# A change to a kernel

A Trainium2 kernel in Tile. Each change is traced through the code before it is run; then its result is given, and at the end why.

## The inputs

From the reference program:

~~~python
kernel_name = 'mk_adaln_d2_jaxref_r8_2ca892'
~~~

The reference program's inputs, by name, type and shape:

~~~text
L0_attn_x: float32 [2, 2048, 128]
L0_attn_Wq: float32 [128, 128]
L0_attn_Wk: float32 [128, 128]
L0_attn_Wv: float32 [128, 128]
L0_attn_Wo: float32 [128, 128]
L0_attn_alpha_raw: float32 [1, 16, 1, 1]
L0_attn_beta_raw: float32 [1, 16, 1, 1]
L0_ffn_Wqkv: float32 [6, 128, 3072]
L0_ffn_q_scale: float32 [6, 64]
L0_ffn_k_scale: float32 [6, 64]
L0_ffn_Wo: float32 [6, 1024, 128]
L0_ffn_ln_g: float32 [6, 128]
L0_ffn_ln_b: float32 [6, 128]
L0_ffn_W1: float32 [6, 128, 682]
L0_ffn_b1: float32 [6, 682]
L0_ffn_W2: float32 [6, 341, 128]
L0_ffn_b2: float32 [6, 128]
L0_c: float32 [2, 128]
L0_wmod: float32 [128, 768]
L1_attn_ln1_w: float32 [128]
L1_attn_ln1_b: float32 [128]
L1_attn_q_w: float32 [64, 128]
L1_attn_q_b: float32 [64]
L1_attn_k_w: float32 [64, 128]
L1_attn_k_b: float32 [64]
L1_attn_v_w: float32 [128, 128]
L1_attn_v_b: float32 [128]
L1_attn_o_w: float32 [128, 128]
L1_attn_o_b: float32 [128]
L1_attn_ln2_w: float32 [128]
L1_attn_ln2_b: float32 [128]
L1_attn_f1_w: float32 [512, 128]
L1_attn_f1_b: float32 [512]
L1_attn_f2_w: float32 [128, 512]
L1_attn_f2_b: float32 [128]
L1_ffn_wqkv: float32 [2, 128, 1536]
L1_ffn_q_scale: float32 [2, 64]
L1_ffn_k_scale: float32 [2, 64]
L1_ffn_wo: float32 [2, 512, 128]
L1_ffn_ln_g: float32 [2, 128]
L1_ffn_ln_b: float32 [2, 128]
L1_ffn_w1: float32 [2, 128, 682]
L1_ffn_b1: float32 [2, 682]
L1_ffn_w2: float32 [2, 341, 128]
L1_ffn_b2: float32 [2, 128]
L1_c: float32 [2, 128]
L1_wmod: float32 [128, 768]
~~~

## The kernel

This version passes the check below. Parts that the changes do not touch are left out, as marked.

~~~python
import math
from contextlib import ExitStack, contextmanager
import numpy as np
import concourse.bass as bass
import concourse.tile as tile
from concourse import mybir
from concourse.masks import make_identity
from concourse._compat import with_exitstack
F32 = mybir.dt.float32
BF16 = mybir.dt.bfloat16
I32 = mybir.dt.int32
AF = mybir.ActivationFunctionType
ALU = mybir.AluOpType
AX = mybir.AxisListType
B, N, D = 2, 2048, 128
T = B * N
NBLK = N // 512
NTILE = N // 128
# ... lines 19 to 25 left out
FFN0 = ("L0", 16, 32, 6)
FFN1 = ("L1", 8, 64, 2)
def shape_constants():
# ... lines 29 to 31 left out
    pos = np.arange(N, dtype=np.float32)
# ... lines 33 to 41 left out
    for pre, _, w, _ in (FFN0, FFN1):
# ... lines 43 to 49 left out
        first = ok & ~((np.arange(128)[:, None] < w) & (j < w))
        c[f"{pre}_mask"] = np.stack([np.where(first, 0.0, NEG), np.where(ok, 0.0, NEG)], 1)
    i = (np.arange(128) % 64)[:, None]
    c["mask_chunk"] = np.where(np.arange(64)[None, :] <= i, 0.0, NEG)
    hd = np.arange(128)
    c["headsel"] = (hd[:, None] // 8 == np.arange(16)[None, :]) * 1.0
    c["tri"] = (hd[:, None] <= hd[None, :]) * 1.0
    return {k: np.ascontiguousarray(v, dtype=np.float32) for k, v in c.items()}
@with_exitstack
def tile_kernel(ctx: ExitStack, tc: tile.TileContext, a: dict, out: bass.AP):
    nc = tc.nc
    DRAM = bass.MemoryType.DRAM
# ... lines 62 to 67 stand in the diff
    def banks(name):
        with tc.tile_pool(name=name, bufs=2, space=PSUM) as p:
            cur[0] = p
            yield p
    def ps(tag, shape=(128, 512)):
        return cur[0].tile(list(shape), F32, tag=tag, name=f"ps_{tag}")
    def load(name, shape, pool=const, view=None):
        t = pool.tile(list(shape), F32, tag=f"c_{name}", name=f"c_{name}")
        nc.sync.dma_start(t, a[name] if view is None else view)
        return t
    def bc(ap, shape):
        return ap.to_broadcast(list(shape))
    ident = const.tile([128, 128], F32, name="ident")
    make_identity(nc, ident)
    ones = const.tile([128, 128], F32, name="ones")
    nc.vector.memset(ones, 1.0)
    onesm = const.tile([128, 128], F32, name="onesm")
    nc.vector.memset(onesm, 1.0 / 128.0)
    nhalf = const.tile([128, 1], F32, name="nhalf")
    nc.vector.memset(nhalf, -0.5)
    identb = const.tile([128, 128], BF16, name="identb")
    nc.vector.tensor_copy(identb, ident)
    cen = const.tile([128, 128], F32, name="cen")
    nc.vector.tensor_tensor(cen, ident, onesm, ALU.subtract)
    xD = dram.tile([128, T], F32, name="xD")
    def load_x(blk, pool):
        t = pool.tile([128, 512], F32, name="xb")
        nc.sync.dma_start(t, xD[:, blk * 512:(blk + 1) * 512])
        return t
    def store_x(blk, t):
        nc.sync.dma_start(xD[:, blk * 512:(blk + 1) * 512], t)
    def modulation(pre):
        m = keep.tile([128, 6, 2], F32, name=f"{pre}_m")
        with tc.tile_pool(name=f"{pre}_modp", bufs=1) as mp, banks(f"{pre}_psm"):
# ... lines 102 to 104 left out
            nc.scalar.activation(e, c, AF.Exp, scale=-1.0)
            nc.vector.tensor_scalar(e, e, 1.0, None, ALU.add)
# ... lines 107 to 109 left out
            pm = ps("A")
            for k in range(6):
                nc.tensor.matmul(
                    pm[:, 2 * k:2 * k + 2], lhsT=w[:, k * 128:(k + 1) * 128], rhs=s,
                    start=True, stop=True,
                )
            nc.vector.tensor_copy(m.rearrange("p k b -> p (k b)"), pm[:, 0:12])
# ... lines 117 to 128 left out
    def normed(h, pool):
        mu = ps("A")
        nc.tensor.matmul(mu, lhsT=onesm, rhs=h, start=True, stop=True)
        xc = pool.tile([128, 512], F32, name="ln_xc")
        nc.vector.tensor_tensor(xc, h, mu, ALU.subtract)
        sq = pool.tile([128, 512], F32, name="ln_sq")
        nc.scalar.activation(sq, xc, AF.Square)
        vp = ps("T")
        for j in range(4):
            nc.tensor.matmul(
                vp[:, j:j + 1], lhsT=sq[:, j * 128:(j + 1) * 128], rhs=onesm[:, 0:1],
                start=True, stop=True,
            )
        ve = pool.tile([128, 4], F32, name="ln_ve")
        nc.vector.tensor_scalar(ve, vp[:, 0:4], 1e-5, None, ALU.add)
        rt = pool.tile([128, 4], F32, name="ln_rt")
        nc.gpsimd.tensor_tensor(rt, ve, bc(nhalf, (128, 4)), ALU.pow)
        rp = ps("A")
        for j in range(4):
            nc.tensor.matmul(
                rp[:, j * 128:(j + 1) * 128], lhsT=bc(rt[:, j:j + 1], (128, 128)), rhs=ident,
# ... lines 150 to 152 left out
        nc.vector.tensor_tensor(xn, xc, rp, ALU.mult)
        return xn
    def rsqrt_quick(scr, n, pool):
# ... lines 156 to 158 left out
        nc.vector.tensor_scalar(
            y.bitcast(I32), xm.bitcast(I32), -0.5, RSQ_SEED, ALU.mult, ALU.add
        )
        nc.vector.tensor_tensor(p, xm, y, ALU.mult)
        hs_ = pool.tile([128, n], F32, name="rq_h")
        nc.vector.tensor_tensor(hs_, p, y, ALU.mult)
        nc.vector.tensor_tensor(h, p, y, ALU.mult)
        nc.vector.scalar_tensor_tensor(p, h, RSQ_A[0], hs_, ALU.add, ALU.mult)
        for c in RSQ_A[1:3]:
            nc.vector.scalar_tensor_tensor(p, p, c, hs_, ALU.add, ALU.mult)
        r = pool.tile([128, n], F32, name="rq_y", bufs=2)
        nc.vector.scalar_tensor_tensor(r, p, RSQ_A[3], y, ALU.add, ALU.mult)
        return r
    def l0_attention(m):
        cp = ctx2.enter_context(tc.tile_pool(name="a_c", bufs=1))
        wT = load("L0_attn_wT", (128, 3, 128), cp)
        woT = load("L0_attn_WoT", (128, 128), cp)
        headsel = load("headsel", (128, 16), cp)
        cmask = load("mask_chunk", (128, 64), cp)
        na = load("L0_attn_a8", (128, 1), cp)
        be = cp.tile([128, 128], F32, name="be")
        nc.sync.dma_start(be, a["L0_attn_b8"].partition_broadcast(128))
        for v, k in ((na, -0.5), (be, 2.0)):
            nc.scalar.activation(v, v, AF.Exp, scale=-1.0)
            nc.vector.tensor_scalar(v, v, 1.0, None, ALU.add)
            nc.vector.reciprocal(v, v)
# ... lines 185 to 194 stand in the diff
        nc.vector.tensor_scalar(wo10, woT, 0.1 * math.sqrt(8.0), None, ALU.mult)
        wkv = cp.tile([128, 2, 128], F32, name="wkv")
        nc.vector.tensor_copy(wkv[:, 0], wT[:, 1, :])
        nc.vector.tensor_tensor(wkv[:, 1], wT[:, 2, :], be, ALU.mult)
        hp = ctx2.enter_context(tc.tile_pool(name="a_h", bufs=1))
        ctx2.enter_context(tc.manual_schedule())
# ... lines 201 to 208 stand in the diff
        kr = hp.tile([128, 8, 512], F32, tag="kr", name="kr")
        with tc.tile_pool(name="a_p", bufs=2) as wp, tc.tile_pool(
            name="a_psP", bufs=2, space=PSUM
# ... lines 212 to 221 stand in the diff
                xn = P["xn", g] = wp.tile([128, 8, D], F32, name="xn")
                nc.gpsimd.tensor_tensor(xn, xt, bc(mu.unsqueeze(2), (128, 8, D)), ALU.subtract)
                sq = wp.tile([128, 8, D], F32, name="sq", bufs=1)
                nc.scalar.activation(sq, xn, AF.Square)
                ve = wp.tile([128, 8], F32, name="ve")
                nc.vector.tensor_reduce(ve, sq, AX.X, ALU.add)
                nc.vector.tensor_scalar(ve, ve, 1.0 / 128.0, 1e-5, ALU.mult, ALU.add)
                rt = wp.tile([128, 8], F32, name="rt")
                nc.gpsimd.tensor_tensor(rt, ve, bc(nhalf, (128, 8)), ALU.pow)
                nc.gpsimd.tensor_tensor(xn, xn, bc(rt.unsqueeze(2), (128, 8, D)), ALU.mult)
            def dims_first(blk):
                b = blk // NBLK
                ts_ = []
                for nm in ("xt", "xn"):
                    pt = pp.tile([128, 512], F32, tag="T", name="ps_x", bufs=3)
                    for c in range(4):
                        nc.tensor.transpose(
                            pt[:, c * 128:(c + 1) * 128],
                            P[nm, blk // 2][:, 4 * (blk % 2) + c, :], ident,
                        )
                    ts_.append(pt)
                xb = wp.tile([128, 512], F32, name="xb")
                nc.scalar.copy(xb, ts_[0])
                store_x(blk, xb)
                nc.scalar.activation(
                    hT[:, blk * 512:(blk + 1) * 512], ts_[1], AF.Identity,
                    bias=m[:, 0, b:b + 1], scale=m[:, 1, b:b + 1],
                )
            def project(blk):
                n0 = blk * 512
                pk = pp.tile([128, 4, 2, 128], F32, tag="K", name="ps_k")
                for c in range(4):
                    nc.tensor.matmul(
                        pk[:, c].rearrange("p s f -> p (s f)"),
                        lhsT=hT[:, n0 + c * 128:n0 + (c + 1) * 128],
                        rhs=wkv.rearrange("p s f -> p (s f)"), start=True, stop=True,
                    )
                pq = pp.tile([128, 512], F32, tag="T", name="ps_q", bufs=3)
                nc.tensor.matmul(
                    pq, lhsT=wT[:, 0, :], rhs=hT[:, n0:n0 + 512], start=True, stop=True
                )
                ksq = wp.tile([128, 4, 128], F32, name="ksq")
                nc.scalar.activation(ksq, pk[:, :, 0, :], AF.Square)
                nc.scalar.copy(vt[:, 4 * blk:4 * blk + 4, :], pk[:, :, 1, :])
                nc.scalar.mul(qT[:, n0:n0 + 512], pq, 1.0 / math.sqrt(8.0))
                ss = pp.tile([128, 4, 64], F32, tag="R", name="ps_r", bufs=1)
                nc.vector.tensor_reduce(
                    ss[:, 0], ksq.rearrange("p c (h d) -> p (c h) d", d=8), AX.X, ALU.add
                )
                rk = rsqrt_quick([ss[:, k] for k in range(4)], 64, wp)
                kn = P["kn", blk] = wp.tile([128, 4, 128], F32, name="kn")
                for c in range(4):
                    v = lambda t: t.rearrange("p (h d) -> p h d", d=8)
                    nc.vector.scalar_tensor_tensor(
                        v(kn[:, c]), v(pk[:, c, 0]), RSQ_C,
                        bc(rk[:, 16 * c:16 * c + 16].unsqueeze(2), (128, 16, 8)),
                        ALU.mult, ALU.mult,
                    )
            def keys(blk):
                sl = slice(blk * 512, (blk + 1) * 512)
                pt = pp.tile([128, 512], F32, tag="T", name="ps_kt", bufs=3)
                kn = P.pop(("kn", blk))
                for c in range(4):
                    nc.tensor.transpose(pt[:, c * 128:(c + 1) * 128], kn[:, c], ident)
                nc.scalar.copy(kT[:, sl], pt)
                nc.sync.dma_start(kdr[:, sl], kT[:, sl])
                v = kdr[0:16, sl]
                nc.sync.dma_start(
# ... lines 290 to 305 stand in the diff
        po = psS.tile([128, 2, 2, 2, 128], F32, name="ps_o")
        psZ = ExitStack()
        zp = psZ.enter_context(tc.tile_pool(name="a_psZ", bufs=1, space=PSUM))
        def bank(name):
            return psT.tile([128, 512], F32, tag="T", name=f"ps_{name}")
        def regroup():
            kv = kr.rearrange("p d (c t) -> p t c d", t=64)
            for lo in (48, 32, 16, 0):
                (nc.scalar.copy if lo % 32 else nc.gpsimd.tensor_copy)(
# ... lines 315 to 321 stand in the diff
        nc.vector.tensor_copy(z, zi)
        zks = zp.tile([128, 2, 4, 8, 8], F32, name="zks")
        def step(t):
            full = (128, 8, 8, 8)
            kt = bc(kd[:, t].unsqueeze(2), full)
            four = zks[:, t // 4 % 2]
            zk = four[:, t % 4]
            tm = wk.tile([128, 8, 8, 8], F32, name="tm")
            nc.vector.tensor_tensor(tm, z, kt, ALU.mult)
            nc.vector.tensor_reduce(zk, tm, AX.X, ALU.add)
            up = wk.tile([128, 8, 8, 8], F32, name="up")
            nc.vector.tensor_tensor(up, bc(zk.unsqueeze(3), full), kt, ALU.mult)
            flat = lambda v: v.rearrange("p c r e -> p (c r e)")
            nc.vector.scalar_tensor_tensor(
                flat(z), flat(up), na[:, 0:1], flat(z), ALU.mult, ALU.add
            )
            if t % 4 == 0:
                nc.scalar.copy(
                    wr[:, :, :, t:t + 4], four.rearrange("p t c r -> p r c t")
                )
        vbd = []
        for i in range(2):
            v = wk.tile([128, 2, 8, 72], F32, name=f"vbd{i}", bufs=1)
            nc.gpsimd.memset(v, 0.0)
            vbd.append(v)
        order = [16 * b + j for j in range(16) for b in range(B)]
        NT = len(order)
        L = [dict() for _ in order]
        def spread(i):
            t0 = 128 * order[i]
            kx = L[i]["kx"] = wk.tile([128, 2, 8, 64], F32, name="kx")
            nc.gpsimd.tensor_tensor(
                kx,
                bc(kT[:, t0:t0 + 128].rearrange("p (c j) -> p c j", c=2).unsqueeze(2),
                   (128, 2, 8, 64)),
                bc(sel8.unsqueeze(1).unsqueeze(3), (128, 2, 8, 64)), ALU.mult,
            )
        def scores(i):
            t0 = 128 * order[i]
            kx = L[i].pop("kx")
            sp = L[i]["s"] = psS.tile([128, 1024], F32, name="ps_s")
            for q in range(2):
                nc.tensor.matmul(
                    sp[:, 512 * q:512 * q + 512], lhsT=identb,
                    rhs=maskb.rearrange("p h k -> p (h k)"), start=True, stop=False,
                )
            for c in range(2):
                for q in range(2):
                    nc.tensor.matmul(
                        sp[64 * c:64 * c + 64, 512 * q:512 * q + 512],
                        lhsT=qT[64 * q:64 * q + 64, t0 + 64 * c:t0 + 64 * c + 64],
                        rhs=kx[64 * q:64 * q + 64, c].rearrange("p h j -> p (h j)"),
                        start=False, stop=True,
                    )
        def shifted(i):
            v = L[i].pop("s").rearrange("p (q h k) -> p h q k", q=2, h=8)
            mx = wk.tile([128, 8, 2], F32, name="mx")
            nc.vector.tensor_reduce(mx, v, AX.X, ALU.max)
            sm = L[i]["p"] = wk.tile([128, 8, 2, 64], F32, name="sm", bufs=3)
            nc.vector.tensor_tensor(sm, v, bc(mx.unsqueeze(3), (128, 8, 2, 64)), ALU.subtract)
            nc.scalar.activation(sm, sm, AF.Exp)
        def weights(i):
            sm = L[i]["p"]
            rs = wk.tile([128, 8, 2], F32, name="rs")
            nc.vector.tensor_reduce(rs, sm, AX.X, ALU.add)
            nc.vector.reciprocal(rs, rs)
            nc.gpsimd.tensor_tensor(sm, sm, bc(rs.unsqueeze(3), (128, 8, 2, 64)), ALU.mult)
        def keys_first(i):
            sm = L[i].pop("p")
            pT = L[i]["pT"] = wk.tile([128, 8, 128], F32, name="pT")
            for g in range(2):
                pt = bank("pT")
                for j in range(4):
                    nc.tensor.transpose(
                        pt[:, j * 128:(j + 1) * 128],
                        sm[:, 4 * g + j].rearrange("p q k -> p (q k)"), ident,
                    )
                nc.scalar.copy(pT[:, 4 * g:4 * g + 4].rearrange("p h i -> p (h i)"), pt)
        def values(i):
            t0 = 128 * order[i]
            for c in range(2):
                for q in range(2):
                    nc.tensor.matmul(
                        po[64 * q:64 * q + 64, q, 1, i % 2, 64 * c:64 * c + 64],
                        lhsT=hT[:, t0 + 64 * c:t0 + 64 * c + 64],
                        rhs=wT[:, 2, 64 * q:64 * q + 64], start=True, stop=True,
                    )
            for q in range(2):
                qs = slice(64 * q, 64 * q + 64)
                nc.scalar.copy(
# ... lines 412 to 442 stand in the diff
                for j in range(4):
                    nc.tensor.transpose(
                        p[:, 128 * j:128 * j + 128],
                        wr[:, r + j, 2 * cp_:2 * cp_ + 2, :].rearrange("p c t -> p (c t)"), ident,
                    )
                nc.scalar.copy(
                    E["wt"][:, :, cp_, :, r:r + 4],
                    p.rearrange("p (r h g) -> p g h r", r=4, h=16),
# ... lines 451 to 513 stand in the diff
                nc.sync.dma_start(
                    bass.AP(v.tensor, v.offset, [[8 * 512, 16], [64, 8], [1, 64]]),
                    zs[:, e].rearrange("p c r -> p (c r)"),
                )
        todo = [lambda t=t: step(t) for t in reversed(range(64))]
        todo.append(products_done)
# ... lines 520 to 562 stand in the diff
        HPG = 512 // (2 * W)
        NO = 128 // (2 * W)
        assert H == 2 * HPG and H == 8 * NO
        INNER = H * DH
# ... lines 567 to 574 stand in the diff
        nc.sync.dma_start(sc[:, 1, :], a[f"{pre}_sck"])
        back = load(f"{pre}_back", (128, 1), hsp)
        cos = load("cos", (128, NTILE, DH), hsp)
        sin = load("sin", (128, NTILE, DH), hsp)
        maskb = hsp.tile([128, 2, HPG, 2 * W], BF16, name="maskb")
        qsc = hsp.tile([128, 2, depth, DH], F32, name="qsc")
        for s, nm in ((0, "q_scale"), (1, "k_scale")):
            nc.sync.dma_start(
                qsc[:, s].rearrange("p l d -> p (l d)"),
                a[f"{pre}_ffn_{nm}"].rearrange("l d -> (l d)").partition_broadcast(128),
            )
        vec = hsp.tile([128, depth, 9], F32, name="vec")
        nc.sync.dma_start(vec, a[f"{pre}_ffn_vec"])
        with banks(f"{pre}_psl"), tc.tile_pool(name=f"{pre}_ln", bufs=2) as wp:
            mask = load(f"{pre}_mask", (128, 2, 2 * W), wp)
            for r in range(2):
# ... lines 591 to 597 stand in the diff
                    nc.vector.tensor_scalar(
                        hs[0][lo:lo + 64, b, n0 + sh:n0 + sh + 512], xn[lo:lo + 64, :],
                        m[lo:lo + 64, 4, b:b + 1], m[lo:lo + 64, 3, b:b + 1],
                        ALU.mult, ALU.add,
                    )
        pipe = ctx2.enter_context(ExitStack())
        wpool = pipe.enter_context(tc.tile_pool(name=f"{pre}_w", bufs=2))
        wk = pipe.enter_context(tc.tile_pool(name=f"{pre}_k", bufs=1))
        psA = pipe.enter_context(tc.tile_pool(name=f"{pre}_psA", bufs=2, space=PSUM))
        psT = pipe.enter_context(tc.tile_pool(name=f"{pre}_psT", bufs=4, space=PSUM))
        def wide(name):
            return psA.tile([128, 1024], F32, tag="A", name=f"ps_{name}")
        def bank(name):
            return psT.tile([128, 512], F32, tag="T", name=f"ps_{name}")
        wts = {}
        def load_proj(l, u):
            w = wpool.tile([128, 1024], F32, tag="wp", name="wp", bufs=4)
# ... lines 615 to 622 left out
        def load_ff(l):
            w1 = wk.tile([128, 2 * HID], F32, name="w1")
# ... lines 625 to 631 left out
        def fold_ff(l):
            w1 = wts[l, "raw"]
            cg = wk.tile([128, 128], F32, name="cg")
            nc.vector.tensor_scalar(cg, cen, vec[:, l, 6:7], None, ALU.mult)
            wf = wpool.tile([128, 2 * HID], F32, name="wf")
            for lo, hi in ((0, 512), (512, 2 * HID)):
                p = bank("wf")
                nc.tensor.matmul(p[:, 0:hi - lo], lhsT=cg, rhs=w1[:, lo:hi], start=True, stop=True)
                nc.scalar.copy(wf[:, lo:hi], p[:, 0:hi - lo])
            c0 = wpool.tile([128, 6], F32, name="c0")
            p = bank("c0")
# ... lines 643 to 674 left out
        tiles = [(l, b, t) for l in range(depth) for t in range(NTILE) for b in range(B)]
# ... lines 676 to 678 left out
        def project(i, u):
# ... lines 680 to 686 left out
            sq = wk.tile([128, 1024], F32, name="sq", bufs=2)
# ... lines 688 to 772 left out
        def scores(i):
            l, b, t = tiles[i]
            qT, kT = st[i].pop("q"), st[i].pop("k")
            sp = wide("s")
            for q in range(2):
                nc.tensor.matmul(
                    sp[:, 512 * q:512 * q + 512], lhsT=identb,
                    rhs=maskb[:, 0 if t == 0 else 1].rearrange("p h k -> p (h k)"),
                    start=True, stop=False,
                )
            for cc in range(HPG):
                for q in range(2):
                    for w in range(NW):
                        c0 = 512 * q + 2 * W * cc
                        nc.tensor.matmul(
                            sp[W * w:W * w + W, c0:c0 + 2 * W],
                            lhsT=qT[64 * q:64 * q + 64, cc, W * w:W * w + W],
                            rhs=kT[64 * q:64 * q + 64, cc, W * w:W * w + 2 * W],
                            start=False, stop=(cc == HPG - 1),
                        )
            v = lambda x: x.rearrange("p (h k) -> p h k", k=2 * W)
            mx = wk.tile([128, H], F32, name="mx")
            nc.vector.tensor_reduce(mx, v(sp), AX.X, ALU.max)
            sm = wk.tile([128, 1024], F32, name="sm", bufs=2)
            nc.vector.tensor_tensor(
                v(sm), v(sp), bc(mx.unsqueeze(2), (128, H, 2 * W)), ALU.subtract
            )
            st[i]["p"] = sm
# ... lines 801 to 810 left out
        def keys_first_(i):
            sm = st[i].pop("p")
            pT = wk.tile([128, 2, 4, 128], F32, name="pT")
# ... lines 814 to 820 left out
        def mix(i):
            pT, v2 = st[i].pop("pT"), st[i].pop("v")
            po = [bank("o") for _ in range(NO)]
            on = wk.tile([128, NO, 4, 128], F32, name="on")
            for c in range(4):
                for s in range(NO):
                    kp = slice(2 * W * s, 2 * W * (s + 1))
                    for q in range(2):
                        co = 128 * c + 64 * q
                        for w in range(NW):
                            nc.tensor.matmul(
                                po[s][W * w:W * w + W, co:co + 64],
                                lhsT=pT[kp, q, c, W * w:W * w + W],
                                rhs=v2[kp, w, co:co + 64], start=True, stop=True,
                            )
            for s in range(NO):
                nc.scalar.copy(on[:, s].rearrange("p c i -> p (c i)"), po[s])
            st[i]["on"] = on
# ... lines 839 to 847 left out
        def project_out(i):
            l, b, t = tiles[i]
            oT = st[i].pop("o")
            py = bank("y")
# ... lines 852 to 858 left out
        def add_out(i):
            l, b, t = tiles[i]
            py = st[i].pop("y")
# ... lines 862 to 868 left out
        def feed_forward(l, b, blk):
            n0 = blk * 512
            x = hs[1][:, b, n0:n0 + 512]
            S = {}
            def centre():
                p = bank("c")
                nc.tensor.matmul(p, lhsT=cen, rhs=x, start=True, stop=True)
                S["sq"] = wk.tile([128, 512], F32, name="fsq")
                nc.scalar.activation(S["sq"], p, AF.Square)
            def variance():
                p = bank("var")
                for j in range(4):
                    nc.tensor.matmul(
                        p[:, j:j + 1], lhsT=S["sq"][:, j * 128:(j + 1) * 128], rhs=onesm[:, 0:1],
                        start=True, stop=True,
                    )
                ve = wk.tile([128, 4], F32, name="fve")
                nc.vector.tensor_scalar(ve, p[:, 0:4], 1e-5, None, ALU.add)
                S["rt"] = wk.tile([128, 4], F32, name="frt")
                nc.gpsimd.tensor_tensor(S["rt"], ve, bc(nhalf, (128, 4)), ALU.pow)
            def scale():
                p = bank("r")
                for j in range(4):
                    nc.tensor.matmul(
                        p[:, j * 128:(j + 1) * 128], lhsT=bc(S["rt"][:, j:j + 1], (128, 128)),
                        rhs=ident, start=True, stop=True,
                    )
                S["x"] = wk.tile([128, 512], F32, name="fx")
                nc.vector.tensor_tensor(S["x"], x, p, ALU.mult)
# ... lines 898 to 990 left out
        with tc.tile_pool(name=f"{pre}_end", bufs=2) as wp:
            for blk in range(T // 512):
                b, n0 = blk // NBLK, (blk % NBLK) * 512
                xb = load_x(blk, wp)
                for lo, sh in ((0, 0), (64, 1)):
                    xs = xb[lo:lo + 64, :]
# ... lines 997 to 1001 left out
    def l1_attention(m):
        ctx2.enter_context(banks("ps_l"))
        cp = ctx2.enter_context(tc.tile_pool(name="l_c", bufs=1))
# ... lines 1005 to 1013 left out
        wp = ctx2.enter_context(tc.tile_pool(name="l_w", bufs=2))
        for b in range(B):
            kv = wp.tile([64, 256], F32, name="kv")
            nc.vector.memset(kv, 0.0)
            for bk in range(NBLK):
                h = wp.tile([128, 512], F32, name="h")
                blk = b * NBLK + bk
                xb = load_x(blk, wp)
# ... lines 1022 to 1040 left out
                qT, kT = qk
                aT = wp.tile([128, 512], F32, name="aT")
                for c in range(4):
                    cs = slice(128 * c, 128 * c + 128)
                    pk = ps("T")
                    nc.tensor.transpose(pk[:, 0:64], kT[:, cs], ident[0:64, 0:64])
                    nc.tensor.matmul(pk[:, 128:256], lhsT=xn[:, cs], rhs=qkw[:, 128:256],
                                     start=True, stop=True)
                    kt = wp.tile([128, 64], F32, name="kt")
                    nc.scalar.copy(kt, pk[:, 0:64])
                    vt = wp.tile([128, 128], F32, name="vt")
                    nc.vector.tensor_tensor(vt, pk[:, 128:256], vb, ALU.add)
                    pa = ps("A")
                    nc.tensor.matmul(pa[:, 0:128], lhsT=kT[:, cs], rhs=qT[:, cs], start=True, stop=True)
                    am = wp.tile([128, 128], F32, name="am")
                    nc.vector.tensor_tensor(am, pa[:, 0:128], tri, ALU.mult)
                    pn = ps("O")
                    for j, lh in enumerate((vt, ones)):
                        js = slice(128 * j, 128 * j + 128)
                        nc.tensor.matmul(pn[:, js], lhsT=lh, rhs=am, start=True, stop=False)
                        nc.tensor.matmul(pn[:, js], lhsT=kv[:, js], rhs=qT[:, cs], start=False, stop=True)
                    de = wp.tile([128, 128], F32, name="de")
                    nc.vector.tensor_scalar(de, pn[:, 128:256], 1e-6, None, ALU.add)
# ... lines 1064 to 1066 left out
                    nc.tensor.matmul(pkv[0:64, 0:128], lhsT=kt, rhs=vt, start=True, stop=True)
                    nc.tensor.matmul(pkv[0:64, 128:256], lhsT=kt, rhs=ones, start=True, stop=True)
                    kvn = wp.tile([64, 256], F32, name="kv")
                    nc.vector.tensor_tensor(kvn, kv, pkv[0:64, 0:256], ALU.add)
                    kv = kvn
                py = ps("A")
                nc.tensor.matmul(py, lhsT=owT, rhs=aT, start=True, stop=True)
                x1 = wp.tile([128, 512], F32, name="x1")
                nc.vector.scalar_tensor_tensor(x1, py, vec[:, 2:3], h, ALU.add, ALU.add)
                xn = normed(x1, wp)
                nc.vector.tensor_scalar(xn, xn, vec[:, 3:4], vec[:, 4:5], ALU.mult, ALU.add)
                gs = []
                for c in range(4):
                    pf = ps("S")
                    nc.tensor.matmul(pf, lhsT=f1T[:, 128 * c:128 * c + 128], rhs=xn, start=True, stop=True)
                    g = wp.tile([128, 512], F32, name=f"g{c}")
                    nc.scalar.activation(g, pf, AF.Gelu, bias=vec[:, 6 + c:7 + c])
                    gs.append(g)
                py = ps("O")
                for c in range(4):
                    nc.tensor.matmul(py, lhsT=f2T[:, c, :], rhs=gs[c], start=(c == 0), stop=(c == 3))
                h2 = wp.tile([128, 512], F32, name="h2")
                nc.vector.scalar_tensor_tensor(h2, py, vec[:, 5:6], x1, ALU.add, ALU.add)
                nc.vector.scalar_tensor_tensor(xb, h2, m[:, 2, b:b + 1], xb, ALU.mult, ALU.add)
# ... lines 1091 to 1099 stand in the diff
        with ExitStack() as ctx2:
            part()
    with tc.tile_pool(name="xout", bufs=2) as xo, banks("ps_out"):
        for g in range(T // 512):
            pt = ps("T")
            xb = load_x(g, xo)
            for c in range(4):
                nc.tensor.transpose(
                    pt[:, c * 128:(c + 1) * 128], xb[:, c * 128:(c + 1) * 128], ident
                )
            o = xo.tile([128, 4, D], F32, name="o")
            nc.scalar.copy(o.rearrange("p c d -> p (c d)"), pt)
# ... lines 1112 to 1114 left out
def laid_out(i):
    d = {"x": i["L0_attn_x"].reshape(T, D)}
    d["L0_attn_wT"] = np.stack([i["L0_attn_Wq"].T, i["L0_attn_Wk"].T, i["L0_attn_Wv"].T], 1)
    d["L0_attn_WoT"] = i["L0_attn_Wo"].T
    d["L0_attn_a8"] = np.repeat(i["L0_attn_alpha_raw"].reshape(16), 8)[:, None]
    d["L0_attn_b8"] = np.repeat(i["L0_attn_beta_raw"].reshape(16), 8)
    for pre in ("L0", "L1"):
        d[f"{pre}_cT"] = i[f"{pre}_c"].T
# ... lines 1123 to 1133 left out
        for s in range(2):
            for c, sz in enumerate(HSZ):
                o = HID * s + 128 * c
                vec[:sz, :, 3 * s + c] = b1[:, o:o + sz].T
        for c, n in ((6, "ln_g"), (7, "ln_b"), (8, "b2")):
            vec[:, :, c] = get(n).T
        d[f"{pre}_ffn_vec"] = vec
    d["L1_attn_qkvT"] = np.concatenate([i[f"L1_attn_{n}_w"].T for n in "qkv"], 1)
    d["L1_attn_oT"] = i["L1_attn_o_w"].T
    d["L1_attn_f1T"] = i["L1_attn_f1_w"].T
    d["L1_attn_f2T"] = i["L1_attn_f2_w"].T.reshape(4, 128, 128).transpose(1, 0, 2)
    names = ("ln1_w", "ln1_b", "o_b", "ln2_w", "ln2_b", "f2_b")
    d["L1_attn_vec"] = np.concatenate(
        [np.stack([i[f"L1_attn_{n}"] for n in names], 1), i["L1_attn_f1_b"].reshape(4, 128).T], 1
# ... lines 1148 to 1169 left out
~~~

## The check

Each version is built for the chip and then run in the instruction-level simulator with its race detector on. The run must end, and the outputs must be finite and agree with the reference within bounds. A version can fail by a data race, a semaphore race, a deadlock, NaN or inf, wrong values, a read of memory that it has not written, or a refusal by the build. The simulator fills memory that was never written with NaN and refuses most reads of bytes that still belong to an earlier tile. Tile gives a tile its slot at its first write; tiles of one tag take their slots in the order in which the code first writes them, while other ready work may be reordered; a deadlock over slots is found when the kernel is built.

## Change 1, to the kernel above

~~~diff
--- before.py
+++ after.py
@@ -62,6 +62,7 @@
     PSUM = bass.MemoryType.PSUM
     const = ctx.enter_context(tc.tile_pool(name="const", bufs=1))
     keep = ctx.enter_context(tc.tile_pool(name="keep", bufs=1))
+    states = ctx.enter_context(tc.tile_pool(name="states", bufs=1))
     dram = ctx.enter_context(tc.tile_pool(name="dram", bufs=1, space=DRAM))
     cur = [None]
     @contextmanager
@@ -185,10 +186,6 @@
             nc.vector.tensor_scalar(v, v, k, None, ALU.mult)
         sel8 = cp.tile([128, 8], F32, name="sel8")
         nc.vector.tensor_tensor(sel8, headsel[:, 0:8], headsel[:, 8:16], ALU.add)
-        hb = cp.tile([128, 128], F32, name="hb")
-        nc.vector.tensor_copy(
-            hb.rearrange("p (h d) -> p h d", d=8), bc(headsel.unsqueeze(2), (128, 16, 8))
-        )
         maskb = cp.tile([128, 8, 64], BF16, name="maskb")
         nc.vector.tensor_copy(maskb, bc(cmask.unsqueeze(1), (128, 8, 64)))
         wo10 = cp.tile([128, 128], F32, name="wo10")
@@ -201,8 +198,8 @@
         hT = hp.tile([128, T], F32, name="hT")
         qT = hp.tile([128, T], F32, name="qT")
         kT = hp.tile([128, T], F32, name="kT")
-        vt = hp.tile([128, T // 128, 128], F32, name="vt")
-        kd = hp.tile([128, 64, 8, 8], F32, tag="kd", name="kd")
+        vt = states.tile([128, T // 128, 128], F32, tag="hs1", name="vt")
+        kd = states.tile([128, 64, 8, 8], F32, tag="hs0", name="kd")
         wr = hp.tile([128, 8, 8, 64], F32, tag="wr", name="wr")
         kdr = dram.tile([128, T], F32, name="kdr")
         prd = dram.tile([128, 512], F32, name="prd")
@@ -212,10 +209,7 @@
         ) as pp:
             P = {}
             def norm(g):
-                xt = P["xt", g] = wp.tile([128, 8, D], F32, name="xt", bufs=3)
-                nc.sync.dma_start(
-                    xt, a["x"][g * 1024:(g + 1) * 1024, :].rearrange("(c p) d -> p c d", p=128)
-                )
+                xt = P["xt", g]
                 mu = wp.tile([128, 8], F32, name="mu")
                 nc.vector.tensor_reduce(mu, xt, AX.X, ALU.add)
                 nc.vector.tensor_scalar(mu, mu, 1.0 / 128.0, None, ALU.mult)
@@ -290,16 +284,21 @@
                     kr[blk:blk + 121:8, :, :],
                     bass.AP(v.tensor, v.offset, [[8 * T, 16], [T, 8], [1, 512]]),
                 )
+            for g in range(4):
+                xt = P["xt", g] = wp.tile([128, 8, D], F32, name="xt", bufs=4)
+                nc.sync.dma_start(
+                    xt, a["x"][g * 1024:(g + 1) * 1024, :].rearrange("(c p) d -> p c d", p=128)
+                )
             norm(0)
             for j in range(-1, 9):
-                if j % 2 == 1 and j < 7:
-                    norm((j + 1) // 2)
+                if j in (-1, 1, 3):
+                    norm((j + 3) // 2)
+                if j + 1 < 8:
+                    dims_first(j + 1)
                 if 0 <= j < 8:
                     project(j)
                 if 1 <= j:
                     keys(j - 1)
-                if j + 1 < 8:
-                    dims_first(j + 1)
         wk = ctx2.enter_context(tc.tile_pool(name="a_w", bufs=2))
         psS = ctx2.enter_context(tc.tile_pool(name="a_psS", bufs=1, space=PSUM))
         psT = ctx2.enter_context(tc.tile_pool(name="a_psT", bufs=2, space=PSUM))
@@ -315,7 +314,7 @@
                     kd[:, lo:lo + 16], kv[:, lo:lo + 16]
                 )
         z = zp.tile([128, 8, 8, 8], F32, name="z")
-        zi = wk.tile([128, 8, 8, 8], F32, name="zi", bufs=1)
+        zi = wk.tile([128, 8, 8, 8], F32, tag="z", name="zi", bufs=1)
         nc.vector.memset(zi, 0.0)
         for r in range(8):
             nc.vector.memset(zi[:, :, r, r:r + 1], 1.0)
@@ -412,31 +411,33 @@
                     vbd[i % 2][qs, :, :, 0:8],
                     po[qs, q, 1, i % 2].rearrange("p (c h e) -> p c h e", c=2, h=8),
                 )
-        def mix(i):
+        def mix(i, c):
             t0 = 128 * order[i]
             vf = vbd[i % 2].rearrange("p c h x -> p c (h x)")
-            pT = L[i].pop("pT")
-            for c in range(2):
-                for h in range(8):
-                    for q in range(2):
-                        qs = slice(64 * q, 64 * q + 64)
-                        nc.tensor.matmul(
-                            po[qs, q, 0, i % 2, 64 * c:64 * c + 64],
-                            lhsT=vf[qs, c, 64 * h:64 * h + 64],
-                            rhs=pT[qs, h, 64 * c:64 * c + 64], start=(h == 0), stop=(h == 7),
-                        )
-            for q in range(2):
+            pT = L[i]["pT"]
+            for h in range(8):
+                for q in range(2):
+                    qs = slice(64 * q, 64 * q + 64)
+                    nc.tensor.matmul(
+                        po[qs, q, 0, i % 2, 64 * c:64 * c + 64],
+                        lhsT=vf[qs, c, 64 * h:64 * h + 64],
+                        rhs=pT[qs, h, 64 * c:64 * c + 64], start=(h == 0), stop=(h == 7),
+                    )
+            for q in range(2 * c):
                 qs = slice(64 * q, 64 * q + 64)
                 nc.scalar.copy(hT[qs, t0:t0 + 128], po[qs, q, 0, i % 2])
         E = {}
+        QS = [slice(0, 64), slice(64, 128)]
         def turn_products():
             psZ.close()
-            E["n"] = ctx2.enter_context(tc.tile_pool(name="a_psN", bufs=2, space=PSUM))
+            pool = ctx2.enter_context(tc.tile_pool(name="a_psN", bufs=1, space=PSUM))
+            E["p"] = pool.tile([128, 2, 512], F32, name="ps_n")
             pc = wk.tile([128, 64, 8], F32, name="pc", bufs=1)
             nc.sync.dma_start(pc.rearrange("p n r -> p (n r)"), prd)
             E["pc"] = pc
             E["wt"] = hp.tile([128, 8, 4, 16, 8], F32, tag="kr", name="wt")
-            E["xs2"] = hp.tile([128, 2, 2, 8, 128], F32, tag="kd", name="xs")
+            E["hs"] = states.tile([128, B, N + 1], F32, tag="hs0", name="hs0")
+            nc.vector.memset(E["hs"][64:128, :, 0:1], 0.0)
         def turn_writes(cp_):
             for r in range(0, 8, 4):
                 p = bank("w")
@@ -451,63 +452,125 @@
                 )
         def transitions(g):
             if g == 0:
-                E["bd2"] = hp.tile([128, 2, 2, 8, 128], F32, tag="wr", name="bd")
+                v = hp.tile([128, 4096], F32, tag="wr", name="bx")
+                E["bd2"] = v[:, 0:2048].rearrange("p (i b n f) -> p i b n f", i=2, b=2, n=8)
+                E["xs"] = v[:, 2048:4096].rearrange("p (b n f) -> p b n f", b=2, n=8)
             bd = E["bd"] = E["bd2"][:, g % 2]
             for b in range(B):
-                sh = (128, 8, 16, 8)
+                sh = (128, 8, 8, 8)
                 nc.gpsimd.tensor_tensor(
-                    bd[:, b].rearrange("p n (h r) -> p n h r", h=16),
+                    bd[:, b].rearrange("p n (h r) -> p n h r", h=8),
                     bc(E["pc"][:, 32 * b + 8 * g:32 * b + 8 * g + 8, :].unsqueeze(2), sh),
-                    bc(headsel.unsqueeze(1).unsqueeze(3), sh), ALU.mult,
+                    bc(sel8.unsqueeze(1).unsqueeze(3), sh), ALU.mult,
+                )
+            rm = E["rm"] = wk.tile([128, 2, 2, 4, 64], F32, name="rm")
+            for par in range(2):
+                p = bank("r")
+                ts_ = QS[par]
+                for b in range(B):
+                    for k in range(4):
+                        n = 8 * g + 2 * k + par
+                        for q in range(2):
+                            nc.tensor.matmul(
+                                p[QS[q], 256 * b + 64 * k:256 * b + 64 * k + 64],
+                                lhsT=E["wt"][ts_, 4 * b + g, k, 8 * q:8 * q + 8, :].rearrange(
+                                    "p h r -> p (h r)"),
+                                rhs=vt[ts_, 16 * b + n // 2, QS[q]], start=True, stop=True,
+                            )
+                sh = (128, 8, 8, 8)
+                nc.vector.tensor_tensor(
+                    rm[:, par].rearrange("p b k (h d) -> p (b k) h d", d=8),
+                    p.rearrange("p (m h d) -> p m h d", m=8, h=8),
+                    bc(sel8.unsqueeze(1).unsqueeze(3), sh), ALU.mult,
                 )
         def chain(n):
             c = n % 8
-            if c == 0:
-                transitions(n // 8)
-                E["xs"] = E["xs2"][:, n // 8 % 2]
-            p = E["n"].tile([128, 4, 128], F32, name="ps_n")
+            pm = E["p"][:, :, 128 * (n % 2):128 * (n % 2) + 128].rearrange(
+                "p q (b f) -> p q b f", b=2)
+            px = E["p"][:, :, 256:512].rearrange("p q (b f) -> p q b f", b=2)
             if n < 31:
                 for b in range(B):
-                    if n:
+                    for q in range(2):
+                        if n:
+                            nc.tensor.matmul(
+                                pm[QS[q], q, b], lhsT=E["bd"][QS[q], b, c],
+                                rhs=E["m"][QS[q], b], start=True, stop=False,
+                            )
+                    for q in range(2):
                         nc.tensor.matmul(
-                            p[:, b], lhsT=E["bd"][:, b, c], rhs=E["m"][:, b], start=True, stop=False
+                            pm[QS[q], q, b], lhsT=ident[QS[q], QS[q]],
+                            rhs=E["rm"][QS[q], c % 2, b, c // 2], start=(n == 0), stop=True,
                         )
-                    hs_ = slice(64 * (n % 2), 64 * (n % 2) + 64)
-                    nc.tensor.matmul(
-                        p[:, b],
-                        lhsT=E["wt"][hs_, 4 * b + n // 8, c // 2].rearrange("p h r -> p (h r)"),
-                        rhs=vt[hs_, 16 * b + n // 2, :], start=(n == 0), stop=True,
-                    )
+                mn = wk.tile([128, 2, 64], F32, name="mn")
+                for q in range(2):
+                    nc.vector.tensor_copy(mn[QS[q]], pm[QS[q], q])
             if n:
                 for b in range(B):
+                    for q in range(2):
+                        nc.tensor.matmul(
+                            px[QS[q], q, b], lhsT=E["m"][QS[q], b], rhs=wo10[QS[q], :],
+                            start=True, stop=True,
+                        )
+                for q in range(2):
+                    nc.scalar.copy(E["xs"][QS[q], :, c, :], px[QS[q], q])
+            if n < 31:
+                E["m"] = mn
+        F = {}
+        def out_(blk):
+            b, g = blk // NBLK, blk % NBLK
+            sl = slice(blk * 512, blk * 512 + 512)
+            py = bank("y")
+            nc.tensor.matmul(py, lhsT=woT, rhs=hT[:, sl], start=True, stop=False)
+            for c in range(8):
+                if g + c:
+                    t0 = blk * 512 + 64 * c
                     nc.tensor.matmul(
-                        p[:, 2 + b], lhsT=E["m"][:, b], rhs=wo10, start=True, stop=True
-                    )
-                nc.scalar.copy(E["xs"][:, :, c, :], p[:, 2:4])
-            if n < 31:
-                mn = wk.tile([128, 2, 128], F32, name="mn")
-                nc.vector.tensor_tensor(
-                    mn, p[:, 0:2], bc(hb.unsqueeze(1), (128, 2, 128)), ALU.mult
-                )
-                E["m"] = mn
+                        py[:, 64 * c:64 * c + 64], lhsT=E["xs"][:, b, c, :],
+                        rhs=qT[:, t0:t0 + 64], start=False, stop=(c == 7),
+                    )
+            xb = F[blk] = load_x(blk, wk)
+            nc.vector.scalar_tensor_tensor(xb, py, m[:, 2, b:b + 1], xb, ALU.mult, ALU.add)
+            store_x(blk, xb)
+        def centre(blk):
+            p = bank("c")
+            nc.tensor.matmul(p, lhsT=cen, rhs=F.pop(blk), start=True, stop=True)
+            sq = F["sq", blk] = wk.tile([128, 512], F32, name="sq", bufs=1)
+            nc.scalar.activation(sq, p, AF.Square)
+            xc = F["xc", blk] = wk.tile([128, 512], F32, name="xc")
+            nc.vector.tensor_copy(xc, p)
+        def variance(blk):
+            p = bank("var")
+            sq = F.pop(("sq", blk))
+            for j in range(4):
+                nc.tensor.matmul(
+                    p[:, j:j + 1], lhsT=sq[:, j * 128:(j + 1) * 128], rhs=onesm[:, 0:1],
+                    start=True, stop=True,
+                )
+            ve = wk.tile([128, 4], F32, name="ve")
+            nc.vector.tensor_scalar(ve, p[:, 0:4], 1e-5, None, ALU.add)
+            rt = F["rt", blk] = wk.tile([128, 4], F32, name="rt")
+            nc.gpsimd.tensor_tensor(rt, ve, bc(nhalf, (128, 4)), ALU.pow)
+        def scale(blk):
+            b, n0 = blk // NBLK, blk % NBLK * 512
+            p = bank("rt")
+            rt = F.pop(("rt", blk))
+            for j in range(4):
+                nc.tensor.matmul(
+                    p[:, j * 128:(j + 1) * 128], lhsT=bc(rt[:, j:j + 1], (128, 128)),
+                    rhs=ident, start=True, stop=True,
+                )
+            xc = F.pop(("xc", blk))
+            nc.vector.tensor_tensor(xc, xc, p, ALU.mult)
+            for lo, sh in ((0, 0), (64, 1)):
+                nc.scalar.activation(
+                    E["hs"][lo:lo + 64, b, n0 + sh:n0 + sh + 512], xc[lo:lo + 64, :],
+                    AF.Identity, bias=m[lo:lo + 64, 3, b:b + 1], scale=m[lo:lo + 64, 4, b:b + 1],
+                )
         def finish(g):
-            for b in range(B):
-                blk = b * NBLK + g
-                sl = slice(blk * 512, blk * 512 + 512)
-                py = bank("y")
-                nc.tensor.matmul(py, lhsT=woT, rhs=hT[:, sl], start=True, stop=False)
-                for c in range(8):
-                    if g + c:
-                        t0 = blk * 512 + 64 * c
-                        nc.tensor.matmul(
-                            py[:, 64 * c:64 * c + 64], lhsT=E["xs"][:, b, c, :],
-                            rhs=qT[:, t0:t0 + 64], start=False, stop=(c == 7),
-                        )
-                xb = load_x(blk, wk)
-                nc.vector.scalar_tensor_tensor(xb, py, m[:, 2, b:b + 1], xb, ALU.mult, ALU.add)
-                store_x(blk, xb)
+            bs = (g, NBLK + g)
+            return [lambda f=f, k=k: f(k) for f in (out_, centre, variance, scale) for k in bs]
         def products_done():
-            zs = wk.tile([128, 8, 8, 8], F32, name="zs", bufs=1)
+            zs = wk.tile([128, 8, 8, 8], F32, tag="z", name="zs", bufs=1)
             nc.scalar.copy(zs, z.rearrange("p c r e -> p e c r"))
             for e in range(8):
                 v = prd[e:e + 1, :]
@@ -520,43 +583,55 @@
         todo.append(turn_products)
         todo += [lambda c=c: turn_writes(c) for c in range(4)]
         for g in range(4):
-            todo += [lambda n=n: chain(n) for n in range(8 * g, 8 * g + 8)]
-            if g < 3:
-                todo.append(lambda g=g: finish(g))
+            todo.append(lambda g=g: transitions(g))
+            c8 = [lambda n=n: chain(n) for n in range(8 * g, 8 * g + 8)]
+            if g:
+                f = finish(g - 1)
+                todo += f[0:2]
+                for x, y in zip(c8, f[2:] + [None, None]):
+                    todo += [x] + ([y] if y else [])
+            else:
+                todo += c8
         done = 0
         def slot(i, part):
             nonlocal done
             if i < 0:
                 return
-            q = 4 * i + part + 1
-            due = 5 * q // 8 if i < 26 else 65 + (len(todo) - 65) * (q - 104) // 24
+            q = 7 * i + part + 1
+            due = 5 * q // 14 if i < 26 else 65 + (len(todo) - 65) * (q - 182) // 42
             while done < due:
                 todo[done]()
                 done += 1
         for i in range(-3, NT):
             if i >= 0:
                 keys_first(i)
-            if 0 <= i + 2 < NT:
-                scores(i + 2)
             if 0 <= i + 1 < NT:
                 weights(i + 1)
             slot(i, 0)
+            if 0 <= i + 2 < NT:
+                scores(i + 2)
+            slot(i, 1)
             if i + 3 < NT:
                 spread(i + 3)
             if 0 <= i + 1 < NT:
                 values(i + 1)
+            slot(i, 2)
             if 0 <= i + 2 < NT:
                 shifted(i + 2)
-            slot(i, 1)
+            slot(i, 3)
             if i >= 0:
-                mix(i)
-            slot(i, 2)
-            slot(i, 3)
+                mix(i, 0)
+                slot(i, 4)
+                mix(i, 1)
+            slot(i, 5)
+            slot(i, 6)
             if i == -1:
                 regroup()
         assert done == len(todo)
-        finish(3)
-    def ffn_model(cfg, m):
+        for f in finish(3):
+            f()
+        return E["hs"]
+    def ffn_model(cfg, m, hs0=None):
         pre, H, W, depth = cfg
         NPR = H // 2
         NW = 128 // W
@@ -567,8 +642,12 @@
         NV = INNER // 512
         units = (((0, 0), (0, 1)), ((1, 0), (1, 1))) if H == 16 else (((0, 0), (1, 0)),)
         hsp = ctx2.enter_context(tc.tile_pool(name=f"{pre}_hs", bufs=1))
-        hs = [hsp.tile([128, B, N + 1], F32, name=f"hs{r}") for r in range(2)]
-        for r in range(2):
+        hs = [hs0] + [
+            states.tile([128, B, N + 1], F32, tag=f"hs{r}", name=f"hs{r}")
+            for r in range(0 if hs0 is None else 1, 2)
+        ]
+        hs = hs[-2:]
+        for r in range(0 if hs0 is None else 1, 2):
             nc.vector.memset(hs[r][64:128, :, 0:1], 0.0)
         sc = hsp.tile([128, 2, DH], F32, name="sc")
         nc.sync.dma_start(sc[:, 0, :], a[f"{pre}_scq"])
@@ -591,7 +670,7 @@
                 nc.vector.tensor_copy(
                     maskb[:, r], bc(mask[:, r].unsqueeze(1), (128, HPG, 2 * W))
                 )
-            for blk in range(T // 512):
+            for blk in range(0 if hs0 is None else T // 512, T // 512):
                 b, n0 = blk // NBLK, (blk % NBLK) * 512
                 xn = normed(load_x(blk, wp), wp)
                 for lo, sh in ((0, 0), (64, 1)):
@@ -1091,9 +1170,10 @@
                 store_x(blk, xb)
     m0 = modulation("L0")
     m1 = modulation("L1")
+    with ExitStack() as ctx2:
+        hs0 = l0_attention(m0)
     for part in (
-        lambda: l0_attention(m0),
-        lambda: ffn_model(FFN0, m0),
+        lambda: ffn_model(FFN0, m0, hs0),
         lambda: l1_attention(m1),
         lambda: ffn_model(FFN1, m1),
     ):
~~~

### Trace

1. The hunks, in order.
- New SBUF pool `states`, bufs=1.
- `hb` goes.
- `vt` and `kd` move to `states`, tags hs1 and hs0.
- `norm` no longer loads; four `xt` loads with bufs=4 come first, and `dims_first(j + 1)` now precedes `project(j)`.
- `zi` and `zs` share tag "z".
- `mix` is split by c.
- One two-bank PSUM tile `ps_n` replaces a rotating one, and `E["hs"]` takes tag hs0.
- `transitions` and `chain` now work on 64-wide halves through `rm`, `bx` and `mn`.
- `finish` becomes eight pieces: out_, centre, variance, scale, with wk tags xb, sq (bufs=1), xc, ve, rt.
- The todo list and slots are re-timed.
- `ffn_model` takes `hs0` and skips its own norm.

2. Does the projection phase hold its slots? `xt` has four tiles and four buffers. `norm` runs at j=-1, 1, 3 for g=1, 2, 3. The xn of g=2 reuses that of g=0, whose last reader is `dims_first(1)`, at j=0, before norm(2). The xn of g=3 needs blocks 2 and 3, turned at j=1 and j=2, before j=3. `project(j)` reads hT written one trip earlier. Closed by these indices.

3. Does the tag hs0 hold? kd is 64·64·4 = 16384 bytes and `E["hs"]` is 2·2049·4 = 16392; the slot takes the larger. kd is last read by step(0), and `turn_products` follows `products_done`. vt is read by `transitions(3)`, while hs1 is first written in the FFN. In FFN1, `[None, t0, t1][-2:]` gives the two tiles. Column 0 of rows 64 to 127 is cleared by the new memset, and `scale` writes the rest of the columns formerly written. Closed.

4. PSUM banks: `po` 4096 bytes is 2, `ps_s` 2, psT 2, z and zks 1 each, so 8. After `psZ.close()`, `ps_n` (2·512·4 = 4096 bytes) takes the last 2. Exactly eight.

5. Do flags in `ps_n` clear a live group? Half q lies in its own bank and partitions QS[q]. For b=0 both halves start and then end with the ident matmul before b=1 starts. The px groups start after that and are single matmuls. The Trainium skill's PSUM page says `first_mm` clears bits over a bank × quadrant, not data, so finished sums stay. At n=0 the ident matmul starts the group itself. Closed.

6. Is the arithmetic of the halves right? rm masks 64×64 blocks by `sel8`, which holds p//8 mod 8, for both halves. bd is likewise (8 chunks, 8 heads, 8 r). The former 128×128 product was block diagonal over heads, so nothing crosses halves. lhsT and rhs start on the same partitions in each call. xs[:, b, c] now has one buffer, and `todo += f[0:2]` puts both `out_` calls of g-1 ahead of chain(8g). For g=0, c=0, `if g + c` skips the chunk never written. `bx` is 16384 bytes, equal to wr, and is first written after the four `turn_writes`. Closed.

7. Is the norm the same? cen is symmetric, ident minus 1/128, so p = x - mean. xc is multiplied by the broadcast rsqrt, then scale m[4] and bias m[3], as in the tensor_scalar of the FFN. The values agree.

8. Are the lifetimes in `finish` met? The list is `for f in (out_, centre, variance, scale) for k in bs`. For g=0: out_(0), out_(4), centre(0), centre(4), variance(0), variance(4), scale(0), scale(4). xb has two buffers and two live tiles. xc, ve and rt inherit bufs=2, which covers two live blocks. `sq` is different: `wk.tile([128, 512], F32, name="sq", bufs=1)`.

9. Trace of `sq`. centre(0) writes sq#0 by `nc.scalar.activation(sq, p, AF.Square)`. centre(4) then asks for sq#1 and its first write needs the one slot. sq#0 is released only after its last reader, the four matmuls of variance(0), which the code issues after centre(4). So the Square of centre(4) waits for instructions behind it in program order.

10. Can the work behind it run anyway? The engines differ: Square on ScalarE, variance on TensorE. The routine enters `tc.manual_schedule()`, whose name and placement suggest that the written order is kept. If each tile write must find its slot in written order, the builder stands at Square(4) with variance(0) never placed.

11. Suppose only each engine's order is fixed. The todo has 65 + 5 + 9 + 3·17 = 130 items; past i=26 the remaining 65 are spread over 42 slots, about 1.5 each. Between centre(4) and variance(0) lies chain(10), so the pair may straddle a slot. Where `keys_first` falls between, its copies of pT sit behind the stuck Square on ScalarE, a strict FIFO by the skill's TensorE page. Its two `bank("pT")` tiles need the psT slot of c(4), held for that same Square. TensorE then stops before variance(0). Where nothing falls between, not even a chain, the variance can take the bank of the first centre and the wait clears. In finish(3) the pieces stand back to back, so only a builder that strictly follows order would stop there.

12. Space: hT, qT, kT, kr, wr and the two states come to about 112 KiB, wk to about 68 KiB and the constants under 12 KiB, which stays clear of 208 KiB.

13. Weighing. Values, PSUM flags and handed-over slots close. What stays open is sq with one buffer and two live tiles in each pair, inside a region of manual schedule. It stands to be met when the kernel is built, as a cycle over the slot. The doubt lies in how freely the order may move, since the printed lines do not define `manual_schedule`. The forecast is a deadlock.

Verdict before the run: it deadlocks (chance of passing: 24 in 100).

### Result

The version deadlocked.

~~~text
DeadlockException: Deadlock detected!
Tile hs1_4460 (needed by I-4461, InstMemset from kernel.py::651) is waiting for a slot of tag 'hs1' (without tag= or offset=, a tile's tag is its name) of pool 'states' (bufs=1); all of that tag's slots are held by vt_212.
Tile hs0_59495 (needed by I-59497, InstMemset from kernel.py::651) is waiting for a slot of tag 'hs0' (without tag= or offset=, a tile's tag is its name) of pool 'states' (bufs=1); all of that tag's slots are held by hs0_3057.
Tile sq_3505 (needed by I-3506, InstActivation from kernel.py::538) is waiting for a slot of tag 'sq' (without tag= or offset=, a tile's tag is its name) of pool 'a_w' (bufs=1); all of that tag's slots are held by sq_3482.
Tile ps_pT_3516 (needed by I-3517, InstMatmult from kernel.py::394) is waiting for a slot of tag 'T' of pool 'a_psT' (bufs=2); all of that tag's slots are held by ps_c_3503, ps_pT_3510.
If the tiles on a line above must be live at the same time, raise bufs= for their tag or give some of them another tag.
  line 1246, in kernel: with tile.TileContext(nc) as tc:
~~~

## Trying a fix

Steps 9 and 11 already found this. sq_3505 is the tile of centre(4), whose Square I-3506 waits for sq_3482 of centre(0); ps_c_3503 and ps_pT_3510 hold both T slots against ps_pT_3516. The hs1 and hs0 lines are later waits behind that stop. In this order the pair of blocks 0 and 4 needs two sq buffers.

~~~diff
--- before.py
+++ after.py
@@ -535,5 +535,5 @@
             p = bank("c")
             nc.tensor.matmul(p, lhsT=cen, rhs=F.pop(blk), start=True, stop=True)
-            sq = F["sq", blk] = wk.tile([128, 512], F32, name="sq", bufs=1)
+            sq = F["sq", blk] = wk.tile([128, 512], F32, name="sq", bufs=2)
             nc.scalar.activation(sq, p, AF.Square)
             xc = F["xc", blk] = wk.tile([128, 512], F32, name="xc")
~~~

The Square of centre(4) gets its own slot, so ps_c_3503 can be released and keys_first goes on; the next pair starts only after both variance calls. The pool a_w grows by 2048 bytes, to about 70 KiB, and the whole stays near 190 KiB. The tags xb, xc, ve and rt already have two buffers. The remaining risk is a value or race fault in the later phases that the deadlock kept from running. Chance of passing: 88 in 100.

The patched version passed the check.

The run confirms that a second `sq` buffer removes the deadlock and that the hs1 and hs0 waits were no faults of their own; it does not show that both slots are needed in every order, and the patched version was not run on a chip. The patch cures the fault. It gives up 2048 bytes per partition and no overlap or part of the change.

## Why change 1 failed

The rule is that a tile takes its slot at its first write, in code order within its tag, and keeps it until its last access; a wait for a slot closes a cycle when all of that tag's slots are held and the last access of each holder itself waits, through data, engine order or another slot, for the waiting write. It comes from the stated check and the message. Here `variance(0)` follows the transposes into ps_pT_3516 on TensorE; that tile waits for a T slot. The readers of ps_c_3503 include the blocked Square I-3506, and the ScalarE copy that reads ps_pT_3510 is queued behind that Square. Before the change, `finish` had no `sq`: each block ran whole, with one `bank("y")` tile and one `xb`.

On a chip. The build stops while the instructions are being ordered, so no program exists and nothing reaches a chip.

The trace in hindsight. Steps 8, 9 and 11 decided it. Step 11 is false in one detail: "Its two `bank("pT")` tiles need the psT slot of c(4)". The first, ps_pT_3510, had a slot; only the second, ps_pT_3516, waited. Step 11 also left "may straddle a slot" open. In `todo`, `centre(4)` is index 85, `chain(10)` 86 and `variance(0)` 87; at `slot(27, 6)`, q = 196 and due = 65 + 65·14//42 = 86, so `keys_first(28)` follows `centre(4)` directly. Step 10 rested on a guess about `manual_schedule`, and the result does not need the strict builder it supposed. Whether `finish(3)` alone would stop was not run.

To carry over. When a stage is run for two blocks before its consumer stage, count live tiles against `bufs`, then work out what the code places between producer and consumer, and whether the consumer that would free the slot waits for the blocked write, directly, through engine order or through another slot.
